# Re-budgeted on-chip buffers in the DLRM tower: three-deep bilinear PSUM ring, six-slot products, 24-slot xt ring, single sum, side and z buffers, with a re-timed side schedule and a streamed last tower

A Trainium2 kernel in raw Bass, reviewed for correctness before it was run.

## The reference

~~~python
import numpy as np
import jax
import jax.numpy as jnp
def _softmax(x, axis=-1):
    return jax.nn.softmax(x, axis=axis)
def _gelu(x):
    return jax.nn.gelu(x, approximate=True)
def _silu(x):
    return jax.nn.silu(x)
def _sigmoid(x):
    return jax.nn.sigmoid(x)
def _layernorm(x, axis=-1, eps=1e-05):
    m = jnp.mean(x, axis=axis, keepdims=True)
    v = jnp.var(x, axis=axis, keepdims=True)
    return (x - m) / jnp.sqrt(v + eps)
def _scatter_add(tgt, idx, src, axis=0):
    return tgt.at[idx].add(src)
def _segment_sum(src, seg, n):
    return jax.ops.segment_sum(src, seg, n)
kernel_name = 'mk_dlrm_tower_d1_rec_r8_ef8a60'
def setup_inputs(seed: int=0):
    np.random.seed(seed)
    _w = jnp.asarray
    def _rec_inputs():
        import jax
        import jax.numpy as jnp
        _tk = jax.random.key(seed)
        dense_ctx = jax.random.normal(jax.random.fold_in(_tk, 190), (2048, 16), jnp.float32)
        ids = jnp.stack([jax.random.randint(jax.random.fold_in(_tk, 200 + f), (2048,), 0, v, jnp.int32) for f, v in enumerate([125000, 12500, 12500, 1250, 1250, 125000, 12500, 12500, 1000, 125000, 12500, 12500, 1000, 1000, 1250, 12500, 1000, 12500, 1250, 1000, 1000, 1250, 1000, 1250, 1000, 1250, 1000, 1000, 1000, 1250, 1250, 1000])], axis=1)
        tbl_0 = 0.05 * jax.random.normal(jax.random.fold_in(_tk, 500 + 0), (125000, 64), jnp.float32)
        tbl_1 = 0.05 * jax.random.normal(jax.random.fold_in(_tk, 500 + 1), (12500, 64), jnp.float32)
        tbl_2 = 0.05 * jax.random.normal(jax.random.fold_in(_tk, 500 + 2), (12500, 64), jnp.float32)
        tbl_3 = 0.05 * jax.random.normal(jax.random.fold_in(_tk, 500 + 3), (1250, 64), jnp.float32)
        tbl_4 = 0.05 * jax.random.normal(jax.random.fold_in(_tk, 500 + 4), (1250, 64), jnp.float32)
        tbl_5 = 0.05 * jax.random.normal(jax.random.fold_in(_tk, 500 + 5), (125000, 64), jnp.float32)
        tbl_6 = 0.05 * jax.random.normal(jax.random.fold_in(_tk, 500 + 6), (12500, 64), jnp.float32)
        tbl_7 = 0.05 * jax.random.normal(jax.random.fold_in(_tk, 500 + 7), (12500, 64), jnp.float32)
        tbl_8 = 0.05 * jax.random.normal(jax.random.fold_in(_tk, 500 + 8), (1000, 64), jnp.float32)
        tbl_9 = 0.05 * jax.random.normal(jax.random.fold_in(_tk, 500 + 9), (125000, 64), jnp.float32)
        tbl_10 = 0.05 * jax.random.normal(jax.random.fold_in(_tk, 500 + 10), (12500, 64), jnp.float32)
        tbl_11 = 0.05 * jax.random.normal(jax.random.fold_in(_tk, 500 + 11), (12500, 64), jnp.float32)
        tbl_12 = 0.05 * jax.random.normal(jax.random.fold_in(_tk, 500 + 12), (1000, 64), jnp.float32)
        tbl_13 = 0.05 * jax.random.normal(jax.random.fold_in(_tk, 500 + 13), (1000, 64), jnp.float32)
        tbl_14 = 0.05 * jax.random.normal(jax.random.fold_in(_tk, 500 + 14), (1250, 64), jnp.float32)
        tbl_15 = 0.05 * jax.random.normal(jax.random.fold_in(_tk, 500 + 15), (12500, 64), jnp.float32)
        tbl_16 = 0.05 * jax.random.normal(jax.random.fold_in(_tk, 500 + 16), (1000, 64), jnp.float32)
        tbl_17 = 0.05 * jax.random.normal(jax.random.fold_in(_tk, 500 + 17), (12500, 64), jnp.float32)
        tbl_18 = 0.05 * jax.random.normal(jax.random.fold_in(_tk, 500 + 18), (1250, 64), jnp.float32)
        tbl_19 = 0.05 * jax.random.normal(jax.random.fold_in(_tk, 500 + 19), (1000, 64), jnp.float32)
        tbl_20 = 0.05 * jax.random.normal(jax.random.fold_in(_tk, 500 + 20), (1000, 64), jnp.float32)
        tbl_21 = 0.05 * jax.random.normal(jax.random.fold_in(_tk, 500 + 21), (1250, 64), jnp.float32)
        tbl_22 = 0.05 * jax.random.normal(jax.random.fold_in(_tk, 500 + 22), (1000, 64), jnp.float32)
        tbl_23 = 0.05 * jax.random.normal(jax.random.fold_in(_tk, 500 + 23), (1250, 64), jnp.float32)
        tbl_24 = 0.05 * jax.random.normal(jax.random.fold_in(_tk, 500 + 24), (1000, 64), jnp.float32)
        tbl_25 = 0.05 * jax.random.normal(jax.random.fold_in(_tk, 500 + 25), (1250, 64), jnp.float32)
        tbl_26 = 0.05 * jax.random.normal(jax.random.fold_in(_tk, 500 + 26), (1000, 64), jnp.float32)
        tbl_27 = 0.05 * jax.random.normal(jax.random.fold_in(_tk, 500 + 27), (1000, 64), jnp.float32)
        tbl_28 = 0.05 * jax.random.normal(jax.random.fold_in(_tk, 500 + 28), (1000, 64), jnp.float32)
        tbl_29 = 0.05 * jax.random.normal(jax.random.fold_in(_tk, 500 + 29), (1250, 64), jnp.float32)
        tbl_30 = 0.05 * jax.random.normal(jax.random.fold_in(_tk, 500 + 30), (1250, 64), jnp.float32)
        tbl_31 = 0.05 * jax.random.normal(jax.random.fold_in(_tk, 500 + 31), (1000, 64), jnp.float32)
        _rk = jax.random.fold_in(_tk, 7)
        W_top1 = 0.0441942 * jax.random.normal(jax.random.fold_in(_tk, 801), (512, 512), jnp.float32)
        W_top2 = 0.0441942 * jax.random.normal(jax.random.fold_in(_tk, 802), (512, 256), jnp.float32)
        W_top3 = 0.0625 * jax.random.normal(jax.random.fold_in(_tk, 803), (256, 1), jnp.float32)
        b_top1 = jnp.zeros((512,), jnp.float32)
        b_top2 = jnp.zeros((256,), jnp.float32)
        return (dense_ctx, ids, tbl_0, tbl_1, tbl_2, tbl_3, tbl_4, tbl_5, tbl_6, tbl_7, tbl_8, tbl_9, tbl_10, tbl_11, tbl_12, tbl_13, tbl_14, tbl_15, tbl_16, tbl_17, tbl_18, tbl_19, tbl_20, tbl_21, tbl_22, tbl_23, tbl_24, tbl_25, tbl_26, tbl_27, tbl_28, tbl_29, tbl_30, tbl_31, W_top1, b_top1, W_top2, b_top2, W_top3)
    dense_ctx, ids, tbl_0, tbl_1, tbl_2, tbl_3, tbl_4, tbl_5, tbl_6, tbl_7, tbl_8, tbl_9, tbl_10, tbl_11, tbl_12, tbl_13, tbl_14, tbl_15, tbl_16, tbl_17, tbl_18, tbl_19, tbl_20, tbl_21, tbl_22, tbl_23, tbl_24, tbl_25, tbl_26, tbl_27, tbl_28, tbl_29, tbl_30, tbl_31, W_top1, b_top1, W_top2, b_top2, W_top3 = _rec_inputs()
    def _L0_rec_setup():
        import jax, jax.numpy as jnp
        import numpy as np
        B, F, E = (512, 32, 64)
        P = F * (F - 1) // 2
        key = jax.random.key(seed)
        k1, k2 = jax.random.split(key)
        x = jax.random.normal(k1, (B, F, E), dtype=jnp.float32)
        kernel = jax.random.normal(k2, (E, P, E), dtype=jnp.float32) * 0.05
        return {'x': x, 'kernel': kernel}
    _L0_rec_all = _L0_rec_setup()
    _L0_rec_in = {k: v for k, v in _L0_rec_all.items() if k in ('kernel',)}
    del _L0_rec_all
    return {'dense_ctx': dense_ctx, 'ids': ids, 'tbl_0': tbl_0, 'tbl_1': tbl_1, 'tbl_2': tbl_2, 'tbl_3': tbl_3, 'tbl_4': tbl_4, 'tbl_5': tbl_5, 'tbl_6': tbl_6, 'tbl_7': tbl_7, 'tbl_8': tbl_8, 'tbl_9': tbl_9, 'tbl_10': tbl_10, 'tbl_11': tbl_11, 'tbl_12': tbl_12, 'tbl_13': tbl_13, 'tbl_14': tbl_14, 'tbl_15': tbl_15, 'tbl_16': tbl_16, 'tbl_17': tbl_17, 'tbl_18': tbl_18, 'tbl_19': tbl_19, 'tbl_20': tbl_20, 'tbl_21': tbl_21, 'tbl_22': tbl_22, 'tbl_23': tbl_23, 'tbl_24': tbl_24, 'tbl_25': tbl_25, 'tbl_26': tbl_26, 'tbl_27': tbl_27, 'tbl_28': tbl_28, 'tbl_29': tbl_29, 'tbl_30': tbl_30, 'tbl_31': tbl_31, 'W_top1': W_top1, 'b_top1': b_top1, 'W_top2': W_top2, 'b_top2': b_top2, 'W_top3': W_top3, 'L0_rec_kernel': _L0_rec_in['kernel']}
def reference(dense_ctx, ids, tbl_0, tbl_1, tbl_2, tbl_3, tbl_4, tbl_5, tbl_6, tbl_7, tbl_8, tbl_9, tbl_10, tbl_11, tbl_12, tbl_13, tbl_14, tbl_15, tbl_16, tbl_17, tbl_18, tbl_19, tbl_20, tbl_21, tbl_22, tbl_23, tbl_24, tbl_25, tbl_26, tbl_27, tbl_28, tbl_29, tbl_30, tbl_31, W_top1, b_top1, W_top2, b_top2, W_top3, L0_rec_kernel):
    import jax
    import jax.numpy as jnp
    def _L0_rec_ref(x, kernel):
        import jax, jax.numpy as jnp
        import numpy as np
        B, F, E = (512, 32, 64)
        P = F * (F - 1) // 2
        nf = x.shape[1]
        row_idx, col_idx = np.triu_indices(nf, k=1)
        p = x[:, row_idx, :]
        q = x[:, col_idx, :]
        kp = jnp.einsum('bpe,fpe,bpf->bp', p, kernel, q)
        return kp
    e = jnp.stack([tbl_0[ids[:, 0]], tbl_1[ids[:, 1]], tbl_2[ids[:, 2]], tbl_3[ids[:, 3]], tbl_4[ids[:, 4]], tbl_5[ids[:, 5]], tbl_6[ids[:, 6]], tbl_7[ids[:, 7]], tbl_8[ids[:, 8]], tbl_9[ids[:, 9]], tbl_10[ids[:, 10]], tbl_11[ids[:, 11]], tbl_12[ids[:, 12]], tbl_13[ids[:, 13]], tbl_14[ids[:, 14]], tbl_15[ids[:, 15]], tbl_16[ids[:, 16]], tbl_17[ids[:, 17]], tbl_18[ids[:, 18]], tbl_19[ids[:, 19]], tbl_20[ids[:, 20]], tbl_21[ids[:, 21]], tbl_22[ids[:, 22]], tbl_23[ids[:, 23]], tbl_24[ids[:, 24]], tbl_25[ids[:, 25]], tbl_26[ids[:, 26]], tbl_27[ids[:, 27]], tbl_28[ids[:, 28]], tbl_29[ids[:, 29]], tbl_30[ids[:, 30]], tbl_31[ids[:, 31]]], axis=1)
    z = _L0_rec_ref(e, L0_rec_kernel)
    z = z.reshape(z.shape[0], -1)
    h = jnp.concatenate([z, dense_ctx], axis=1)
    h = jnp.maximum(h @ W_top1 + b_top1, 0.0)
    h = jnp.maximum(h @ W_top2 + b_top2, 0.0)
    y = h @ W_top3
    return y
_drawn_inputs = setup_inputs
def setup_inputs(seed=0):
    import zlib
    import numpy as np
    out = dict(_drawn_inputs(seed))
    spreads = {'b_top1': (0.0, 0.1), 'b_top2': (0.0, 0.1)}
    factors = {'tbl_0': 6.413,
     'tbl_1': 5.931,
     'tbl_2': 5.79,
     'tbl_3': 5.841,
     'tbl_4': 4.74,
     'tbl_5': 6.029,
     'tbl_6': 5.631,
     'tbl_7': 5.011,
     'tbl_8': 5.646,
     'tbl_9': 5.807,
     'tbl_10': 5.564,
     'tbl_11': 5.427,
     'tbl_12': 5.258,
     'tbl_13': 5.173,
     'tbl_14': 5.735,
     'tbl_15': 5.652,
     'tbl_16': 5.334,
     'tbl_17': 5.952,
     'tbl_18': 5.013,
     'tbl_19': 5.405,
     'tbl_20': 5.226,
     'tbl_21': 5.622,
     'tbl_22': 5.976,
     'tbl_23': 5.897,
     'tbl_24': 5.938,
     'tbl_25': 5.478,
     'tbl_26': 5.614,
     'tbl_27': 5.534,
     'tbl_28': 5.855,
     'tbl_29': 5.589,
     'tbl_30': 5.66,
     'tbl_31': 6.04}
    for name, (base, spread) in spreads.items():
        noise = np.random.default_rng([zlib.crc32(name.encode()), seed]).standard_normal(out[name].shape)
        drawn = base * np.exp(spread * noise) if base else spread * noise
        out[name] = jnp.asarray(drawn.astype(out[name].dtype))
    for name, factor in factors.items():
        out[name] = (out[name] * factor).astype(out[name].dtype)
    return out
~~~

## The kernel before

This version passed the check below.

~~~python
from contextlib import ExitStack
import concourse.bass as bass
from concourse import mybir
F32 = mybir.dt.float32
I32 = mybir.dt.int32
ALU = mybir.AluOpType
ACT = mybir.ActivationFunctionType
B, F, E = 2048, 32, 64
DENSE, H1, H2 = 16, 512, 256
P = 128
N = 512
CHUNKS = B // N
TILES = N // P
PAIRS = F // 2
ROW_RING = 4
SPECIALS = PAIRS // 4
def duo_list():
    duos = []
    for q in range(1, PAIRS):
        own = [("block", s, q) for s in range(q)]
        if q % 4 == 3:
            at = len(own) if q < PAIRS - 1 else 8
            own.insert(at, ("special", q // 4, None))
        duos += own
    return duos
DUO = duo_list()
DUOS = len(DUO)
QUADS = DUOS // 2
FIRST_DUO = {q: DUO.index(("block", 0, q)) for q in range(1, PAIRS)}
SPECIAL_DUO = {u: DUO.index(("special", u, None)) for u in range(SPECIALS)}
Z_QUADS = P // 8
Z_BANKS = -(-QUADS // Z_QUADS)
SUM_ROWS = 2 * (QUADS - (Z_BANKS - 1) * Z_QUADS)
PIECES = [(0, 4)] + [(d, d + 8) for d in range(4, DUOS, 8)]
def field_pair(duo, bank, half):
    kind, s, q = duo
    if kind == "block":
        return 2 * q + bank, 2 * s + half
    a, b, c, d = range(4 * s, 4 * s + 4)
    if bank:
        return (2 * b + 1, 2 * b) if half else (2 * a + 1, 2 * a)
    return (2 * c, 2 * c + 1) if half else (2 * d, 2 * d + 1)
def z_rows():
    rows, dense = [], 0
    for kb in range(Z_BANKS):
        for r in range(P):
            column_tile, s, half = r // 32, r % 32 // 2, r % 2
            quad = kb * Z_QUADS + s
            if quad < QUADS:
                duo = DUO[2 * quad + column_tile // 2]
                rows.append(tuple(sorted(field_pair(duo, column_tile % 2, half))))
            else:
                rows.append(dense)
                dense += 1
    return rows
def side_schedule():
    before = {(c, d): [] for c in range(CHUNKS) for d in range(DUOS)}
    for c in range(CHUNKS):
        for q in range(PAIRS):
            if c == 0:
                at = 0 if q < 2 else max(0, min(FIRST_DUO[q] - 2, 30 + 6 * (q - 8) if q > 7 else DUOS))
                before[0, at - at % 2].append(("turn", 0, q))
            elif q < 8:
                d = 80 + 6 * q if c == 1 else 62 + 7 * q
                before[c - 1, d - d % 2].append(("turn", c, q))
            else:
                d = 4 + 7 * (q - 8)
                before[c, d - d % 2].append(("turn", c, q))
    for c in range(CHUNKS - 1):
        for n in range(4):
            before[c + 1, 6 + 6 * n].append(("layer1", c, n))
        for n in range(2):
            before[c + 1, 34 + 6 * n].append(("layer2", c, n))
        before[c + 1, 46].append(("layer3", c, 0))
    after = [("layer1", CHUNKS - 1, n) for n in range(4)] + [("layer2", CHUNKS - 1, n) for n in range(2)]
    after.append(("layer3", CHUNKS - 1, 0))
    return before, after
SIDE_BEFORE, SIDE_AFTER = side_schedule()
SIDE_ORDER = [job for c in range(CHUNKS) for d in range(DUOS) for job in SIDE_BEFORE[c, d]] + SIDE_AFTER
SIDE = {job: k for k, job in enumerate(SIDE_ORDER)}
def dlrm_tower(nc, ids, tables, pair_kernel, dense, w1, b1, w2, b2, w3, out):
    with ExitStack() as ctx:
        def psum(name, shape):
            return ctx.enter_context(nc.psum_tensor(name, shape, F32))
        def sem(name):
            return ctx.enter_context(nc.semaphore(name))
        def sb(name, shape, dt=F32):
            return ctx.enter_context(nc.sbuf_tensor(name, shape, dt))
        kernel_sb = sb("kernel_sb", [P, DUOS, 2 * E])
        xt = sb("xt", [P, 2, PAIRS, N])
        special = sb("special", [P, 2, 2, N])
        rows = sb("rows", [P, ROW_RING, TILES, 2, E])
        products = sb("products", [P, 4, 2, N])
        z_sb = sb("z_sb", [P, 2, Z_BANKS, N])
        w1_sb = sb("w1_sb", [P, 4, H1])
        w2_sb = sb("w2_sb", [P, 4, H2])
        w3_sb = sb("w3_sb", [P, 2, 32])
        b1_sb = sb("b1_sb", [P, 4])
        b2_sb = sb("b2_sb", [P, 2])
        h1_sb = sb("h1_sb", [P, 4, N])
        h2_sb = sb("h2_sb", [P, 2, N])
        y_sb = sb("y_sb", [P, N])
        idx = sb("idx", [P, CHUNKS, TILES, F], I32)
        identity = sb("identity", [P, P])
        selector = sb("selector", [P, 62])
        y_ps = [psum(f"y_ps{i}", [P, 2, N]) for i in range(2)]
        sum_ps = [psum(f"sum_ps{i}", [P, N]) for i in range(2)]
        side_ps = [psum(f"side_ps{i}", [P, N]) for i in range(2)]
        ids_landed = [sem(f"ids_landed{i}") for i in range(2)]
        rows_landed = [sem(f"rows_landed{i}") for i in range(ROW_RING)]
        identity_cleared = sem("identity_cleared")
        identity_made = sem("identity_made")
        selector_cleared = sem("selector_cleared")
        selector_made = sem("selector_made")
        kernel_landed = [sem(f"kernel_landed{i}") for i in range(len(PIECES))]
        weights_landed = sem("weights_landed")
        dense_landed = [sem(f"dense_landed{c}") for c in range(CHUNKS)]
        side_ready = sem("side_ready")
        side_kept = sem("side_kept")
        special_kept = sem("special_kept")
        duo_ready = sem("duo_ready")
        duo_multiplied = sem("duo_multiplied")
        quad_summed = sem("quad_summed")
        bank_kept = sem("bank_kept")
        out_written = sem("out_written")
        LAST_BANK = Z_BANKS - 1
        def banks_kept(c, kb):
            return c * (Z_BANKS + 3) + (kb + 1 if kb < LAST_BANK else Z_BANKS + 3)
        block = ctx.enter_context(nc.Block())
        @block.gpsimd
        def _(pool):
            nc.gpsimd.memset(identity[:], 0.0).then_inc(identity_cleared, 1)
            pool.wait_ge(identity_cleared, 1)
            nc.gpsimd.affine_select(out=identity[:], in_=identity[:], compare_op=ALU.not_equal, fill=1.0, base=0,
                                    pattern=[[-1, P]], channel_multiplier=1).then_inc(identity_made, 1)
            for c in range(CHUNKS):
                if c < 2:
                    pool.wait_ge(ids_landed[c], 16)
                for q in range(PAIRS):
                    slot = q % ROW_RING
                    if c or q >= ROW_RING:
                        before = c * PAIRS + q - ROW_RING
                        pool.wait_ge(side_ready, SIDE["turn", before // PAIRS, before % PAIRS] + 1)
                    for h in range(2):
                        j = 2 * q + h
                        for t in range(TILES):
                            pool.indirect_dma_start(rows[:, slot, t, h, :], None, tables[j],
                                                    bass.IndirectOffsetOnAxis(ap=idx[:, c, t, j:j + 1], axis=0)
                                                    ).then_inc(rows_landed[slot], 16)
        @block.sync
        def _(sp):
            sp.dma_start(idx[:, 0], ids[:, 0]).then_inc(ids_landed[0], 16)
            for p, (lo, hi) in enumerate(PIECES):
                sp.dma_start(kernel_sb[:, lo:hi, :], pair_kernel[:, lo:hi, :]).then_inc(kernel_landed[p], 16)
                if p == 3:
                    sp.dma_start(idx[:, 1:], ids[:, 1:]).then_inc(ids_landed[1], 16)
            for dst, src in ((w1_sb, w1), (w2_sb, w2), (w3_sb, w3), (b1_sb, b1), (b2_sb, b2)):
                sp.dma_start(dst[:], src).then_inc(weights_landed, 16)
            def place_dense(c):
                for g in range(4):
                    sp.dma_start(z_sb[32 * g + SUM_ROWS:32 * g + 32, c % 2, LAST_BANK, :],
                                 dense[4 * g:4 * g + 4, c * N:c * N + N]).then_inc(dense_landed[c], 16)
            place_dense(0)
            place_dense(1)
            for c in range(CHUNKS):
                if c + 2 < CHUNKS:
                    sp.wait_ge(side_ready, SIDE["layer1", c, 3] + 1)
                    place_dense(c + 2)
                sp.wait_ge(side_kept, SIDE["layer3", c, 0] + 1)
                sp.dma_start(out[:, c * N:c * N + N], y_sb[32 * c:32 * c + 1, :]).then_inc(out_written, 16)
            sp.wait_ge(out_written, CHUNKS * 16)
        @block.tensor
        def _(pe):
            def turn(c, q):
                k = SIDE["turn", c, q]
                pe.wait_ge(rows_landed[q % ROW_RING], (c * (PAIRS // ROW_RING) + q // ROW_RING + 1) * 2 * TILES * 16)
                if k >= 2:
                    pe.wait_ge(side_kept, k - 1)
                for t in range(TILES):
                    last = nc.tensor.transpose(side_ps[k % 2][:, t * P:(t + 1) * P],
                                               rows[:, q % ROW_RING, t].rearrange("p h e -> p (h e)"), identity[:])
                last.then_inc(side_ready, 1)
            def layer1(c, n):
                k = SIDE["layer1", c, n]
                if n == 0:
                    pe.wait_ge(bank_kept, banks_kept(c, LAST_BANK))
                    pe.wait_ge(dense_landed[c], 4 * 16)
                    if c == 0:
                        pe.wait_ge(weights_landed, 5 * 16)
                pe.wait_ge(side_kept, k - 1)
                for kb in range(4):
                    last = nc.tensor.matmul(side_ps[k % 2][:], w1_sb[:, kb, n * P:n * P + P], z_sb[:, c % 2, kb, :],
                                            start=(kb == 0), stop=(kb == 3))
                last.then_inc(side_ready, 1)
            def layer2(c, n):
                k = SIDE["layer2", c, n]
                pe.wait_ge(side_kept, max(k - 1, SIDE["layer1", c, 3] + 1))
                for kb in range(4):
                    last = nc.tensor.matmul(side_ps[k % 2][:], w2_sb[:, kb, n * P:n * P + P], h1_sb[:, kb, :],
                                            start=(kb == 0), stop=(kb == 3))
                last.then_inc(side_ready, 1)
            def layer3(c):
                k = SIDE["layer3", c, 0]
                pe.wait_ge(side_kept, max(k - 1, SIDE["layer2", c, 1] + 1))
                for kb in range(2):
                    last = nc.tensor.matmul(side_ps[k % 2][32 * c:32 * c + 32, :], w3_sb[:, kb, :], h2_sb[:, kb, :],
                                            start=(kb == 0), stop=(kb == 1))
                last.then_inc(side_ready, 1)
            def side(job):
                kind, c, n = job
                if kind == "turn":
                    turn(c, n)
                elif kind == "layer1":
                    layer1(c, n)
                elif kind == "layer2":
                    layer2(c, n)
                else:
                    layer3(c)
            def bilinear(c, d):
                g = c * DUOS + d
                if g >= 2:
                    pe.wait_ge(duo_multiplied, g - 1)
                kind, s, q = DUO[d]
                y, x = y_ps[g % 2], xt[:, c % 2]
                low, high = slice(0, E), slice(E, P)
                if kind == "block":
                    nc.tensor.matmul(y[:, 0, :], kernel_sb[low, d, :], x[low, q, :], start=True, stop=True)
                    last = nc.tensor.matmul(y[:, 1, :], kernel_sb[high, d, :], x[high, q, :], start=True, stop=True)
                else:
                    nc.tensor.matmul(y[low, 0, :], kernel_sb[low, d, low], x[low, 4 * s + 3, :], start=True, stop=True)
                    nc.tensor.matmul(y[low, 1, :], kernel_sb[high, d, low], x[high, 4 * s, :], start=True, stop=True)
                    nc.tensor.matmul(y[high, 0, :], kernel_sb[low, d, high], x[low, 4 * s + 2, :], start=True, stop=True)
                    last = nc.tensor.matmul(y[high, 1, :], kernel_sb[high, d, high], x[high, 4 * s + 1, :],
                                            start=True, stop=True)
                last.then_inc(duo_ready, 1)
            def add_up(c, quad):
                g = c * QUADS + quad
                pe.wait_ge(duo_multiplied, 2 * g + 2)
                kb, s = quad // Z_QUADS, quad % Z_QUADS
                if s == 0 and c * Z_BANKS + kb >= 2:
                    free = c * Z_BANKS + kb - 2
                    pe.wait_ge(bank_kept, banks_kept(free // Z_BANKS, free % Z_BANKS))
                for m in range(4):
                    last = nc.tensor.matmul(sum_ps[kb % 2][32 * m:32 * m + 32, :], selector[:, 30 - 2 * s:62 - 2 * s],
                                            products[:, (2 * g + m // 2) % 4, m % 2, :],
                                            start=(s == 0), stop=(s == Z_QUADS - 1 or quad == QUADS - 1))
                last.then_inc(quad_summed, 1)
            pe.wait_ge(identity_made, 1)
            pe.wait_ge(selector_made, 2)
            for c in range(CHUNKS):
                stored, pieces = 0, 0
                for d in range(DUOS):
                    for job in SIDE_BEFORE[c, d]:
                        side(job)
                    kind, s, q = DUO[d]
                    need = SIDE["turn", c, q if kind == "block" else 4 * s + 3] + 1
                    if need > stored:
                        stored = need
                        pe.wait_ge(side_kept, stored)
                    if c == 0 and pieces < len(PIECES) and PIECES[pieces][0] == d:
                        pe.wait_ge(kernel_landed[pieces], 16)
                        pieces += 1
                    bilinear(c, d)
                    if d % 2 and d > 2:
                        add_up(c, d // 2 - 1)
                    elif d == 1 and c:
                        add_up(c - 1, QUADS - 1)
            add_up(CHUNKS - 1, QUADS - 1)
            for job in SIDE_AFTER:
                side(job)
        @block.scalar
        def _(act):
            def copy(dst, src):
                return nc.scalar.activation(dst, src, ACT.Copy)
            def store(c, q):
                k = SIDE["turn", c, q]
                if c >= 2 and q == 0:
                    act.wait_ge(duo_multiplied, (c - 1) * DUOS)
                act.wait_ge(side_ready, k + 1)
                copy(xt[:, c % 2, q, :], side_ps[k % 2][:]).then_inc(side_kept, 1)
            def keep1(c, n):
                k = SIDE["layer1", c, n]
                if c == 0 and n == 0:
                    act.wait_ge(weights_landed, 5 * 16)
                act.wait_ge(side_ready, k + 1)
                nc.scalar.activation(h1_sb[:, n, :], side_ps[k % 2][:], ACT.Relu,
                                     bias=b1_sb[:, n:n + 1]).then_inc(side_kept, 1)
            def keep2(c, n):
                k = SIDE["layer2", c, n]
                act.wait_ge(side_ready, k + 1)
                nc.scalar.activation(h2_sb[:, n, :], side_ps[k % 2][:], ACT.Relu,
                                     bias=b2_sb[:, n:n + 1]).then_inc(side_kept, 1)
            def keep3(c):
                k = SIDE["layer3", c, 0]
                act.wait_ge(side_ready, k + 1)
                copy(y_sb[32 * c:32 * c + 32, :], side_ps[k % 2][32 * c:32 * c + 32, :]).then_inc(side_kept, 1)
            def keep(job):
                kind, c, n = job
                if kind == "turn":
                    store(c, n)
                elif kind == "layer1":
                    keep1(c, n)
                elif kind == "layer2":
                    keep2(c, n)
                else:
                    keep3(c)
            def special_slots(c, u):
                n = c * SPECIALS + u
                if n >= 2:
                    before = n - 2
                    act.wait_ge(duo_multiplied, before // SPECIALS * DUOS + SPECIAL_DUO[before % SPECIALS] + 1)
                act.wait_ge(side_kept, SIDE["turn", c, 4 * u + 3] + 1)
                low, high, x = slice(0, E), slice(E, P), xt[:, c % 2]
                copy(special[low, u % 2, 1, :], x[low, 4 * u, :]).then_inc(special_kept, 1)
                copy(special[high, u % 2, 1, :], x[low, 4 * u + 1, :]).then_inc(special_kept, 1)
                copy(special[high, u % 2, 0, :], x[high, 4 * u + 2, :]).then_inc(special_kept, 1)
                copy(special[low, u % 2, 0, :], x[high, 4 * u + 3, :]).then_inc(special_kept, 1)
            def copy_bank(c, kb):
                act.wait_ge(quad_summed, c * QUADS + min(Z_QUADS * (kb + 1), QUADS))
                if c >= 2 and kb == 0:
                    act.wait_ge(side_ready, SIDE["layer1", c - 2, 3] + 1)
                if kb < LAST_BANK:
                    copy(z_sb[:, c % 2, kb, :], sum_ps[kb % 2][:]).then_inc(bank_kept, 1)
                else:
                    for g in range(4):
                        part = slice(32 * g, 32 * g + SUM_ROWS)
                        copy(z_sb[part, c % 2, kb, :], sum_ps[kb % 2][part, :]).then_inc(bank_kept, 1)
            for c in range(CHUNKS):
                for d in range(DUOS):
                    for job in SIDE_BEFORE[c, d]:
                        keep(job)
                        if c == 0 and job[0] == "turn" and job[1] == 0 and job[2] % 4 == 3:
                            special_slots(0, job[2] // 4)
                    for u in range(SPECIALS):
                        if c and d == max(0, SPECIAL_DUO[u] - 14):
                            special_slots(c, u)
                    if d % 2 and d > 2 and (d // 2) % Z_QUADS == 0:
                        copy_bank(c, d // 2 // Z_QUADS - 1)
                    if d == 1 and c:
                        copy_bank(c - 1, LAST_BANK)
            copy_bank(CHUNKS - 1, LAST_BANK)
            for job in SIDE_AFTER:
                keep(job)
        @block.vector
        def _(dve):
            nc.vector.memset(selector[:], 0.0).then_inc(selector_cleared, 1)
            dve.wait_ge(selector_cleared, 1)
            nc.vector.memset(selector[0:E, 30:31], 1.0).then_inc(selector_made, 1)
            nc.vector.memset(selector[E:P, 31:32], 1.0).then_inc(selector_made, 1)
            for c in range(CHUNKS):
                for d in range(DUOS):
                    g = c * DUOS + d
                    if g >= 4:
                        dve.wait_ge(quad_summed, g // 2 - 1)
                    dve.wait_ge(duo_ready, g + 1)
                    kind, s, q = DUO[d]
                    if kind == "block":
                        by = xt[:, c % 2, s, :].unsqueeze(1).to_broadcast([P, 2, N])
                    else:
                        dve.wait_ge(special_kept, 4 * (c * SPECIALS + s + 1))
                        by = special[:, s % 2]
                    nc.vector.tensor_tensor(products[:, g % 4], y_ps[g % 2][:], by, ALU.mult).then_inc(duo_multiplied, 1)
def kernel(**inputs):
    import numpy as np
    import concourse.bacc as bacc
    from concourse.bass_utils import run_bass_kernel_spmd
    pair_number = {}
    for i in range(F):
        for j in range(i + 1, F):
            pair_number[i, j] = len(pair_number)
    ids = np.ascontiguousarray(np.asarray(inputs["ids"]).reshape(CHUNKS, TILES, P, F).transpose(2, 0, 1, 3))
    by_pair = np.asarray(inputs["L0_rec_kernel"]).transpose(1, 0, 2)
    pair_kernel = np.empty((2, E, DUOS, 2, E), np.float32)
    for d, duo in enumerate(DUO):
        for bank in range(2):
            for half in range(2):
                moving, by = field_pair(duo, bank, half)
                own = by_pair[pair_number[by, moving]] if by < moving else by_pair[pair_number[moving, by]].T
                pair_kernel[bank, :, d, half, :] = own
    pair_kernel = pair_kernel.reshape(P, DUOS, 2 * E)
    pairs = len(pair_number)
    w1_rows = [pair_number[r] if isinstance(r, tuple) else pairs + r for r in z_rows()]
    w1 = np.ascontiguousarray(np.asarray(inputs["W_top1"])[w1_rows].reshape(4, P, H1).transpose(1, 0, 2))
    w2 = np.ascontiguousarray(np.asarray(inputs["W_top2"]).reshape(4, P, H2).transpose(1, 0, 2))
    w3 = np.ascontiguousarray(np.broadcast_to(np.asarray(inputs["W_top3"]).reshape(2, P).T[:, :, None], (P, 2, 32)))
    b1 = np.ascontiguousarray(np.asarray(inputs["b_top1"]).reshape(4, P).T)
    b2 = np.ascontiguousarray(np.asarray(inputs["b_top2"]).reshape(2, P).T)
    dense = np.ascontiguousarray(np.asarray(inputs["dense_ctx"]).T)
    arrays = {"ids": ids, "pair_kernel": pair_kernel, "dense": dense, "w1": w1, "b1": b1, "w2": w2, "b2": b2, "w3": w3}
    for f in range(F):
        arrays[f"tbl_{f}"] = np.ascontiguousarray(inputs[f"tbl_{f}"])
    nc = bacc.Bacc("TRN2", target_bir_lowering=False, num_devices=1)
    ap = {n: nc.dram_tensor(n + "_dram", a.shape, mybir.dt.from_np(a.dtype), kind="ExternalInput").ap()
          for n, a in arrays.items()}
    out = nc.dram_tensor("out_dram", (1, B), F32, kind="ExternalOutput").ap()
    dlrm_tower(nc, ap["ids"], [ap[f"tbl_{f}"] for f in range(F)], ap["pair_kernel"], ap["dense"], ap["w1"], ap["b1"],
               ap["w2"], ap["b2"], ap["w3"], out)
    r = run_bass_kernel_spmd(nc, [{n + "_dram": a for n, a in arrays.items()}], core_ids=[0])
    return r.results[0]["out_dram"].reshape(B, 1)
~~~

## The change

The change gives the bilinear results a third pair of PSUM banks and the products six slots, so that TensorE and VectorE can run further apart. It pays for the banks by reducing the sum and side buffers to one bank each, and it saves SBUF with a 24-slot `xt` ring and one `z_sb` instead of two. Quad sums are issued two at a time after every fourth duo, and side jobs are moved to just behind those sums so that the single side bank is free when they come. The last chunk's tower uses the idle `y_ps` banks and starts layer 1 before the last z bank is ready.

~~~diff
--- before.py
+++ after.py
@@ -12,8 +12,11 @@
 CHUNKS = B // N
 TILES = N // P
 PAIRS = F // 2
 ROW_RING = 4
+XT_RING = 24
+Y_RING = 3
+PRODUCT_RING = 6
 SPECIALS = PAIRS // 4
 def duo_list():
     duos = []
     for q in range(1, PAIRS):
@@ -52,27 +55,29 @@
             else:
                 rows.append(dense)
                 dense += 1
     return rows
+def quads_after(d):
+    return (d // 2 - 2, d // 2 - 1) if d % 4 == 1 else ()
+def after_sums(d):
+    return d - (d - 2) % 4
 def side_schedule():
     before = {(c, d): [] for c in range(CHUNKS) for d in range(DUOS)}
     for c in range(CHUNKS):
         for q in range(PAIRS):
             if c == 0:
-                at = 0 if q < 2 else max(0, min(FIRST_DUO[q] - 2, 30 + 6 * (q - 8) if q > 7 else DUOS))
-                before[0, at - at % 2].append(("turn", 0, q))
+                at = 0 if q < 2 else FIRST_DUO[q] if q < 7 else after_sums(min(FIRST_DUO[q] - 4, 30 + 6 * (q - 8)))
+                before[0, at].append(("turn", 0, q))
             elif q < 8:
-                d = 80 + 6 * q if c == 1 else 62 + 7 * q
-                before[c - 1, d - d % 2].append(("turn", c, q))
+                before[c - 1, after_sums(82 + 6 * q if c == 1 else 66 + 7 * q)].append(("turn", c, q))
             else:
-                d = 4 + 7 * (q - 8)
-                before[c, d - d % 2].append(("turn", c, q))
+                before[c, after_sums(6 + 7 * (q - 8))].append(("turn", c, q))
     for c in range(CHUNKS - 1):
         for n in range(4):
-            before[c + 1, 6 + 6 * n].append(("layer1", c, n))
+            before[c + 1, after_sums(10 + 8 * n)].append(("layer1", c, n))
         for n in range(2):
-            before[c + 1, 34 + 6 * n].append(("layer2", c, n))
-        before[c + 1, 46].append(("layer3", c, 0))
+            before[c + 1, after_sums(44 + 8 * n)].append(("layer2", c, n))
+        before[c + 1, after_sums(60)].append(("layer3", c, 0))
     after = [("layer1", CHUNKS - 1, n) for n in range(4)] + [("layer2", CHUNKS - 1, n) for n in range(2)]
     after.append(("layer3", CHUNKS - 1, 0))
     return before, after
 SIDE_BEFORE, SIDE_AFTER = side_schedule()
@@ -86,13 +91,13 @@
             return ctx.enter_context(nc.semaphore(name))
         def sb(name, shape, dt=F32):
             return ctx.enter_context(nc.sbuf_tensor(name, shape, dt))
         kernel_sb = sb("kernel_sb", [P, DUOS, 2 * E])
-        xt = sb("xt", [P, 2, PAIRS, N])
+        xt = sb("xt", [P, XT_RING, N])
         special = sb("special", [P, 2, 2, N])
         rows = sb("rows", [P, ROW_RING, TILES, 2, E])
-        products = sb("products", [P, 4, 2, N])
-        z_sb = sb("z_sb", [P, 2, Z_BANKS, N])
+        products = sb("products", [P, PRODUCT_RING, 2, N])
+        z_sb = sb("z_sb", [P, Z_BANKS, N])
         w1_sb = sb("w1_sb", [P, 4, H1])
         w2_sb = sb("w2_sb", [P, 4, H2])
         w3_sb = sb("w3_sb", [P, 2, 32])
         b1_sb = sb("b1_sb", [P, 4])
@@ -102,11 +107,11 @@
         y_sb = sb("y_sb", [P, N])
         idx = sb("idx", [P, CHUNKS, TILES, F], I32)
         identity = sb("identity", [P, P])
         selector = sb("selector", [P, 62])
-        y_ps = [psum(f"y_ps{i}", [P, 2, N]) for i in range(2)]
-        sum_ps = [psum(f"sum_ps{i}", [P, N]) for i in range(2)]
-        side_ps = [psum(f"side_ps{i}", [P, N]) for i in range(2)]
+        y_ps = [psum(f"y_ps{i}", [P, 2, N]) for i in range(Y_RING)]
+        sum_ps = psum("sum_ps", [P, N])
+        side_ps = psum("side_ps", [P, N])
         ids_landed = [sem(f"ids_landed{i}") for i in range(2)]
         rows_landed = [sem(f"rows_landed{i}") for i in range(ROW_RING)]
         identity_cleared = sem("identity_cleared")
         identity_made = sem("identity_made")
@@ -123,8 +128,14 @@
         quad_summed = sem("quad_summed")
         bank_kept = sem("bank_kept")
         out_written = sem("out_written")
         LAST_BANK = Z_BANKS - 1
+        def x_of(c, q):
+            return xt[:, (c * PAIRS + q) % XT_RING]
+        def tower_bank(c, layer, n):
+            if c < CHUNKS - 1 or layer == 3:
+                return side_ps[:]
+            return y_ps[n // 2][:, n % 2] if layer == 1 else y_ps[2][:, n]
         def banks_kept(c, kb):
             return c * (Z_BANKS + 3) + (kb + 1 if kb < LAST_BANK else Z_BANKS + 3)
         block = ctx.enter_context(nc.Block())
         @block.gpsimd
@@ -157,54 +168,74 @@
             for dst, src in ((w1_sb, w1), (w2_sb, w2), (w3_sb, w3), (b1_sb, b1), (b2_sb, b2)):
                 sp.dma_start(dst[:], src).then_inc(weights_landed, 16)
             def place_dense(c):
                 for g in range(4):
-                    sp.dma_start(z_sb[32 * g + SUM_ROWS:32 * g + 32, c % 2, LAST_BANK, :],
+                    sp.dma_start(z_sb[32 * g + SUM_ROWS:32 * g + 32, LAST_BANK, :],
                                  dense[4 * g:4 * g + 4, c * N:c * N + N]).then_inc(dense_landed[c], 16)
             place_dense(0)
-            place_dense(1)
             for c in range(CHUNKS):
-                if c + 2 < CHUNKS:
+                if c + 1 < CHUNKS:
                     sp.wait_ge(side_ready, SIDE["layer1", c, 3] + 1)
-                    place_dense(c + 2)
+                    place_dense(c + 1)
                 sp.wait_ge(side_kept, SIDE["layer3", c, 0] + 1)
                 sp.dma_start(out[:, c * N:c * N + N], y_sb[32 * c:32 * c + 1, :]).then_inc(out_written, 16)
             sp.wait_ge(out_written, CHUNKS * 16)
         @block.tensor
         def _(pe):
             def turn(c, q):
                 k = SIDE["turn", c, q]
                 pe.wait_ge(rows_landed[q % ROW_RING], (c * (PAIRS // ROW_RING) + q // ROW_RING + 1) * 2 * TILES * 16)
-                if k >= 2:
-                    pe.wait_ge(side_kept, k - 1)
+                if k:
+                    pe.wait_ge(side_kept, k)
                 for t in range(TILES):
-                    last = nc.tensor.transpose(side_ps[k % 2][:, t * P:(t + 1) * P],
+                    last = nc.tensor.transpose(side_ps[:, t * P:(t + 1) * P],
                                                rows[:, q % ROW_RING, t].rearrange("p h e -> p (h e)"), identity[:])
                 last.then_inc(side_ready, 1)
             def layer1(c, n):
-                k = SIDE["layer1", c, n]
                 if n == 0:
                     pe.wait_ge(bank_kept, banks_kept(c, LAST_BANK))
                     pe.wait_ge(dense_landed[c], 4 * 16)
                     if c == 0:
                         pe.wait_ge(weights_landed, 5 * 16)
-                pe.wait_ge(side_kept, k - 1)
+                pe.wait_ge(side_kept, SIDE["layer1", c, n])
                 for kb in range(4):
-                    last = nc.tensor.matmul(side_ps[k % 2][:], w1_sb[:, kb, n * P:n * P + P], z_sb[:, c % 2, kb, :],
+                    last = nc.tensor.matmul(tower_bank(c, 1, n), w1_sb[:, kb, n * P:n * P + P], z_sb[:, kb, :],
                                             start=(kb == 0), stop=(kb == 3))
                 last.then_inc(side_ready, 1)
             def layer2(c, n):
-                k = SIDE["layer2", c, n]
-                pe.wait_ge(side_kept, max(k - 1, SIDE["layer1", c, 3] + 1))
+                pe.wait_ge(side_kept, SIDE["layer2", c, n])
                 for kb in range(4):
-                    last = nc.tensor.matmul(side_ps[k % 2][:], w2_sb[:, kb, n * P:n * P + P], h1_sb[:, kb, :],
+                    last = nc.tensor.matmul(tower_bank(c, 2, n), w2_sb[:, kb, n * P:n * P + P], h1_sb[:, kb, :],
                                             start=(kb == 0), stop=(kb == 3))
                 last.then_inc(side_ready, 1)
             def layer3(c):
-                k = SIDE["layer3", c, 0]
-                pe.wait_ge(side_kept, max(k - 1, SIDE["layer2", c, 1] + 1))
+                pe.wait_ge(side_kept, SIDE["layer3", c, 0])
                 for kb in range(2):
-                    last = nc.tensor.matmul(side_ps[k % 2][32 * c:32 * c + 32, :], w3_sb[:, kb, :], h2_sb[:, kb, :],
+                    last = nc.tensor.matmul(tower_bank(c, 3, 0)[32 * c:32 * c + 32, :], w3_sb[:, kb, :], h2_sb[:, kb, :],
+                                            start=(kb == 0), stop=(kb == 1))
+                last.then_inc(side_ready, 1)
+            def last_tower(c):
+                pe.wait_ge(side_kept, SIDE["layer1", c, 0])
+                pe.wait_ge(bank_kept, banks_kept(c, LAST_BANK - 1))
+                for n in range(4):
+                    for kb in range(LAST_BANK):
+                        nc.tensor.matmul(tower_bank(c, 1, n), w1_sb[:, kb, n * P:n * P + P], z_sb[:, kb, :],
+                                         start=(kb == 0), stop=False)
+                pe.wait_ge(bank_kept, banks_kept(c, LAST_BANK))
+                pe.wait_ge(dense_landed[c], 4 * 16)
+                for n in range(4):
+                    nc.tensor.matmul(tower_bank(c, 1, n), w1_sb[:, LAST_BANK, n * P:n * P + P], z_sb[:, LAST_BANK, :],
+                                     start=False, stop=True).then_inc(side_ready, 1)
+                for kb in range(4):
+                    pe.wait_ge(side_kept, SIDE["layer1", c, kb] + 1)
+                    for n in range(2):
+                        last = nc.tensor.matmul(tower_bank(c, 2, n), w2_sb[:, kb, n * P:n * P + P], h1_sb[:, kb, :],
+                                                start=(kb == 0), stop=(kb == 3))
+                        if kb == 3:
+                            last.then_inc(side_ready, 1)
+                for kb in range(2):
+                    pe.wait_ge(side_kept, SIDE["layer2", c, kb] + 1)
+                    last = nc.tensor.matmul(tower_bank(c, 3, 0)[32 * c:32 * c + 32, :], w3_sb[:, kb, :], h2_sb[:, kb, :],
                                             start=(kb == 0), stop=(kb == 1))
                 last.then_inc(side_ready, 1)
             def side(job):
                 kind, c, n = job
@@ -217,33 +248,33 @@
                 else:
                     layer3(c)
             def bilinear(c, d):
                 g = c * DUOS + d
-                if g >= 2:
-                    pe.wait_ge(duo_multiplied, g - 1)
+                if g >= Y_RING:
+                    pe.wait_ge(duo_multiplied, g - Y_RING + 1)
                 kind, s, q = DUO[d]
-                y, x = y_ps[g % 2], xt[:, c % 2]
+                y = y_ps[g % Y_RING]
                 low, high = slice(0, E), slice(E, P)
                 if kind == "block":
-                    nc.tensor.matmul(y[:, 0, :], kernel_sb[low, d, :], x[low, q, :], start=True, stop=True)
-                    last = nc.tensor.matmul(y[:, 1, :], kernel_sb[high, d, :], x[high, q, :], start=True, stop=True)
+                    nc.tensor.matmul(y[:, 0, :], kernel_sb[low, d, :], x_of(c, q)[low, :], start=True, stop=True)
+                    last = nc.tensor.matmul(y[:, 1, :], kernel_sb[high, d, :], x_of(c, q)[high, :], start=True, stop=True)
                 else:
-                    nc.tensor.matmul(y[low, 0, :], kernel_sb[low, d, low], x[low, 4 * s + 3, :], start=True, stop=True)
-                    nc.tensor.matmul(y[low, 1, :], kernel_sb[high, d, low], x[high, 4 * s, :], start=True, stop=True)
-                    nc.tensor.matmul(y[high, 0, :], kernel_sb[low, d, high], x[low, 4 * s + 2, :], start=True, stop=True)
-                    last = nc.tensor.matmul(y[high, 1, :], kernel_sb[high, d, high], x[high, 4 * s + 1, :],
+                    nc.tensor.matmul(y[low, 0, :], kernel_sb[low, d, low], x_of(c, 4 * s + 3)[low, :], start=True, stop=True)
+                    nc.tensor.matmul(y[low, 1, :], kernel_sb[high, d, low], x_of(c, 4 * s)[high, :], start=True, stop=True)
+                    nc.tensor.matmul(y[high, 0, :], kernel_sb[low, d, high], x_of(c, 4 * s + 2)[low, :], start=True, stop=True)
+                    last = nc.tensor.matmul(y[high, 1, :], kernel_sb[high, d, high], x_of(c, 4 * s + 1)[high, :],
                                             start=True, stop=True)
                 last.then_inc(duo_ready, 1)
             def add_up(c, quad):
                 g = c * QUADS + quad
                 pe.wait_ge(duo_multiplied, 2 * g + 2)
                 kb, s = quad // Z_QUADS, quad % Z_QUADS
-                if s == 0 and c * Z_BANKS + kb >= 2:
-                    free = c * Z_BANKS + kb - 2
+                if s == 0 and c * Z_BANKS + kb >= 1:
+                    free = c * Z_BANKS + kb - 1
                     pe.wait_ge(bank_kept, banks_kept(free // Z_BANKS, free % Z_BANKS))
                 for m in range(4):
-                    last = nc.tensor.matmul(sum_ps[kb % 2][32 * m:32 * m + 32, :], selector[:, 30 - 2 * s:62 - 2 * s],
-                                            products[:, (2 * g + m // 2) % 4, m % 2, :],
+                    last = nc.tensor.matmul(sum_ps[32 * m:32 * m + 32, :], selector[:, 30 - 2 * s:62 - 2 * s],
+                                            products[:, (2 * g + m // 2) % PRODUCT_RING, m % 2, :],
                                             start=(s == 0), stop=(s == Z_QUADS - 1 or quad == QUADS - 1))
                 last.then_inc(quad_summed, 1)
             pe.wait_ge(identity_made, 1)
             pe.wait_ge(selector_made, 2)
@@ -260,41 +291,42 @@
                     if c == 0 and pieces < len(PIECES) and PIECES[pieces][0] == d:
                         pe.wait_ge(kernel_landed[pieces], 16)
                         pieces += 1
                     bilinear(c, d)
-                    if d % 2 and d > 2:
-                        add_up(c, d // 2 - 1)
-                    elif d == 1 and c:
-                        add_up(c - 1, QUADS - 1)
+                    for quad in quads_after(d):
+                        if quad >= 0:
+                            add_up(c, quad)
+                        elif c:
+                            add_up(c - 1, QUADS + quad)
+            add_up(CHUNKS - 1, QUADS - 2)
             add_up(CHUNKS - 1, QUADS - 1)
-            for job in SIDE_AFTER:
-                side(job)
+            last_tower(CHUNKS - 1)
         @block.scalar
         def _(act):
             def copy(dst, src):
                 return nc.scalar.activation(dst, src, ACT.Copy)
             def store(c, q):
                 k = SIDE["turn", c, q]
-                if c >= 2 and q == 0:
-                    act.wait_ge(duo_multiplied, (c - 1) * DUOS)
+                if c * PAIRS + q >= XT_RING:
+                    act.wait_ge(duo_multiplied, ((c * PAIRS + q - XT_RING) // PAIRS + 1) * DUOS)
                 act.wait_ge(side_ready, k + 1)
-                copy(xt[:, c % 2, q, :], side_ps[k % 2][:]).then_inc(side_kept, 1)
+                copy(x_of(c, q), side_ps[:]).then_inc(side_kept, 1)
             def keep1(c, n):
                 k = SIDE["layer1", c, n]
                 if c == 0 and n == 0:
                     act.wait_ge(weights_landed, 5 * 16)
                 act.wait_ge(side_ready, k + 1)
-                nc.scalar.activation(h1_sb[:, n, :], side_ps[k % 2][:], ACT.Relu,
+                nc.scalar.activation(h1_sb[:, n, :], tower_bank(c, 1, n), ACT.Relu,
                                      bias=b1_sb[:, n:n + 1]).then_inc(side_kept, 1)
             def keep2(c, n):
                 k = SIDE["layer2", c, n]
                 act.wait_ge(side_ready, k + 1)
-                nc.scalar.activation(h2_sb[:, n, :], side_ps[k % 2][:], ACT.Relu,
+                nc.scalar.activation(h2_sb[:, n, :], tower_bank(c, 2, n), ACT.Relu,
                                      bias=b2_sb[:, n:n + 1]).then_inc(side_kept, 1)
             def keep3(c):
                 k = SIDE["layer3", c, 0]
                 act.wait_ge(side_ready, k + 1)
-                copy(y_sb[32 * c:32 * c + 32, :], side_ps[k % 2][32 * c:32 * c + 32, :]).then_inc(side_kept, 1)
+                copy(y_sb[32 * c:32 * c + 32, :], tower_bank(c, 3, 0)[32 * c:32 * c + 32, :]).then_inc(side_kept, 1)
             def keep(job):
                 kind, c, n = job
                 if kind == "turn":
                     store(c, n)
@@ -309,23 +341,23 @@
                 if n >= 2:
                     before = n - 2
                     act.wait_ge(duo_multiplied, before // SPECIALS * DUOS + SPECIAL_DUO[before % SPECIALS] + 1)
                 act.wait_ge(side_kept, SIDE["turn", c, 4 * u + 3] + 1)
-                low, high, x = slice(0, E), slice(E, P), xt[:, c % 2]
-                copy(special[low, u % 2, 1, :], x[low, 4 * u, :]).then_inc(special_kept, 1)
-                copy(special[high, u % 2, 1, :], x[low, 4 * u + 1, :]).then_inc(special_kept, 1)
-                copy(special[high, u % 2, 0, :], x[high, 4 * u + 2, :]).then_inc(special_kept, 1)
-                copy(special[low, u % 2, 0, :], x[high, 4 * u + 3, :]).then_inc(special_kept, 1)
+                low, high = slice(0, E), slice(E, P)
+                copy(special[low, u % 2, 1, :], x_of(c, 4 * u)[low, :]).then_inc(special_kept, 1)
+                copy(special[high, u % 2, 1, :], x_of(c, 4 * u + 1)[low, :]).then_inc(special_kept, 1)
+                copy(special[high, u % 2, 0, :], x_of(c, 4 * u + 2)[high, :]).then_inc(special_kept, 1)
+                copy(special[low, u % 2, 0, :], x_of(c, 4 * u + 3)[high, :]).then_inc(special_kept, 1)
             def copy_bank(c, kb):
                 act.wait_ge(quad_summed, c * QUADS + min(Z_QUADS * (kb + 1), QUADS))
-                if c >= 2 and kb == 0:
-                    act.wait_ge(side_ready, SIDE["layer1", c - 2, 3] + 1)
+                if c and kb == 0:
+                    act.wait_ge(side_ready, SIDE["layer1", c - 1, 3] + 1)
                 if kb < LAST_BANK:
-                    copy(z_sb[:, c % 2, kb, :], sum_ps[kb % 2][:]).then_inc(bank_kept, 1)
+                    copy(z_sb[:, kb, :], sum_ps[:]).then_inc(bank_kept, 1)
                 else:
                     for g in range(4):
                         part = slice(32 * g, 32 * g + SUM_ROWS)
-                        copy(z_sb[part, c % 2, kb, :], sum_ps[kb % 2][part, :]).then_inc(bank_kept, 1)
+                        copy(z_sb[part, kb, :], sum_ps[part, :]).then_inc(bank_kept, 1)
             for c in range(CHUNKS):
                 for d in range(DUOS):
                     for job in SIDE_BEFORE[c, d]:
                         keep(job)
@@ -333,12 +365,13 @@
                             special_slots(0, job[2] // 4)
                     for u in range(SPECIALS):
                         if c and d == max(0, SPECIAL_DUO[u] - 14):
                             special_slots(c, u)
-                    if d % 2 and d > 2 and (d // 2) % Z_QUADS == 0:
-                        copy_bank(c, d // 2 // Z_QUADS - 1)
-                    if d == 1 and c:
-                        copy_bank(c - 1, LAST_BANK)
+                    for quad in quads_after(d):
+                        if quad >= 0 and quad % Z_QUADS == Z_QUADS - 1:
+                            copy_bank(c, quad // Z_QUADS)
+                        elif quad == -1 and c:
+                            copy_bank(c - 1, LAST_BANK)
             copy_bank(CHUNKS - 1, LAST_BANK)
             for job in SIDE_AFTER:
                 keep(job)
         @block.vector
@@ -349,18 +382,18 @@
             nc.vector.memset(selector[E:P, 31:32], 1.0).then_inc(selector_made, 1)
             for c in range(CHUNKS):
                 for d in range(DUOS):
                     g = c * DUOS + d
-                    if g >= 4:
-                        dve.wait_ge(quad_summed, g // 2 - 1)
+                    if g >= PRODUCT_RING:
+                        dve.wait_ge(quad_summed, (g - PRODUCT_RING) // 2 + 1)
                     dve.wait_ge(duo_ready, g + 1)
                     kind, s, q = DUO[d]
                     if kind == "block":
-                        by = xt[:, c % 2, s, :].unsqueeze(1).to_broadcast([P, 2, N])
+                        by = x_of(c, s).unsqueeze(1).to_broadcast([P, 2, N])
                     else:
                         dve.wait_ge(special_kept, 4 * (c * SPECIALS + s + 1))
                         by = special[:, s % 2]
-                    nc.vector.tensor_tensor(products[:, g % 4], y_ps[g % 2][:], by, ALU.mult).then_inc(duo_multiplied, 1)
+                    nc.vector.tensor_tensor(products[:, g % PRODUCT_RING], y_ps[g % Y_RING][:], by, ALU.mult).then_inc(duo_multiplied, 1)
 def kernel(**inputs):
     import numpy as np
     import concourse.bacc as bacc
     from concourse.bass_utils import run_bass_kernel_spmd
~~~

## The check

The check is the build for the chip, then a run in the instruction-level simulator with its race detector on. The run must end, and the outputs must be finite and agree with the reference within bounds. The ways it can end:

A. it passes
B. a data race: two accesses to the same memory (SBUF, PSUM or DRAM) that nothing orders, a PSUM bank conflict among them
C. a semaphore race: a wait that different increments can meet, or an increment or clear that is not ordered with a wait and can change what the wait sees
D. deadlock or hang: instructions wait on each other for ever, whether the build finds the cycle, the simulator stops, or the run times out
E. NaN or inf turns up in an output or on the way
F. wrong values: finite, but they differ from the reference by more than the check allows
G. a read of memory that was never written or still holds another tile's data, or an access out of bounds
H. the build refuses the kernel: no space, an operand or instruction that the hardware rules do not allow, or a check of the builder such as low-precision accumulation
I. the chip stops the program with an error

## The review, before the run

Constants: DUOS = 124, QUADS = 62, Z_BANKS = 4, SUM_ROWS = 28.

**Capacity.** PSUM holds 3×2 `y_ps` banks, one `sum_ps` and one `side_ps`, which is exactly eight. SBUF comes to about 187 KiB per partition, less than before. Safe.

**y_ps.** Duo g waits `duo_multiplied >= g - 2`, so the previous user g-3 has been read. Safe.

**products.** VectorE waits `quad_summed >= (g - 6)//2 + 1`. For g=6 that is quad 0, which TensorE issues after d=5. For g=10 it is quad 2, issued after d=9. The reader's index `(2*g + m//2) % PRODUCT_RING` is the global duo. No race and no cycle.

**sum_ps.** `quads_after` covers every quad once: d=5 gives (0,1), d=121 gives (58,59), and 60 and 61 fall at d=1 of the next chunk or at the tail. A bank's first sum waits for the previous bank's copy. `banks_kept` counts 7 per chunk, matching 3+4 increments. Safe.

**xt ring.** Slot reuse from index 24 on waits for the whole chunk of the old user: (1,8) waits for 124 and (2,8) for 248. Those duos are issued before the waiting store is due. Every turn precedes its first bilinear (q=15 at d=70 or 54, against 108). Safe.

**special.** It is reused two apart behind `duo_multiplied`, and each needed turn is earlier in ScalarE's order. Safe.

**side_ps.** With one bank, job k on TensorE needs `side_kept >= k`, so every earlier job must already be copied out by ScalarE. This strict alternation must be checked against every other ScalarE wait.

**z_sb, the least trusted place.** It is now single. `copy_bank(c, 0)` overwrites what layer 1 of chunk c-1 reads, so it waits `act.wait_ge(side_ready, SIDE["layer1", c - 1, 3] + 1)`. The data order is right, but the program positions must allow it.

- ScalarE reaches `copy_bank(1, 0)` at d=33 of chunk 1, since `quads_after(33)` is (14, 15) and 15 % 16 is 15.
- `layer1(0, 3)` is placed at `after_sums(10 + 24)` = 34.
- `turn(1, 12)` is placed at `after_sums(6 + 28)` = 34 as well. Turns are appended in the first loop, so the list at (1, 34) is [turn(1,12), layer1(0,3)].

Job numbers: chunk 0 holds jobs 0 to 23. In chunk 1, d=6 is 24, d=10 is 25 and 26, d=18 is 27 and 28, and d=26 is 29 and 30. So turn(1,12) is 31 and layer1(0,3) is 32.

TensorE at d=34 runs turn 31, because `side_kept` has reached 31, and raises `side_ready` to 32. It then enters `layer1(0, 3)` and stops at `pe.wait_ge(side_kept, SIDE["layer1", c, n])`, which needs 32. Only ScalarE's `store(1, 12)` can supply that increment.

ScalarE's `store(1, 12)` comes at d=34, behind `copy_bank(1, 0)` at d=33. That copy waits for `side_ready >= 33`, which only layer1(0,3) can supply. Each engine runs its own stream in order, so neither wait can be met.

VectorE then starves on `duo_ready`. Sync waits on the same `side_ready` value before `place_dense(1)`, and the Pool queue waits on later turns. The old version had two z halves, waited on chunk c-2, and had layer 1 finished at d=24, so this edge did not exist.

**Earlier failures.** Up to chunk 1, d=33, every wait is supplied. `layer1(0,0)` at d=10 needs `bank_kept` 7, given by ScalarE at d=1. Gather slots wait for their turn before reuse. Each wait on a shared DMA semaphore asks for the full count. No race or unwritten read appears before the stall.

**Last tower.** Early layer-1 groups sit in separate `y_ps` banks, so the open accumulations do not clear each other's bits. The `y_ps` banks are free by then, because the final `add_up` waits for all 496 duos. It would be sound if reached.

**Numerics.** The fp32 arithmetic and the weight layouts are untouched.

Chances: A 3%, B 2%, C 1%, D 91%, E 0.5%, F 1%, G 0.5%, H 0.5%, I 0.5%.

Forecast: D

## The result

The version deadlocked.

~~~text
DeadlockException: Deadlock detected!
simulate(): machine quiescent with 42 timeline(s) still parked — deadlock:
  core 0 I-1685: parked on SemWait { wait: SyncWait { sync_type: semaphore, id: 131, ant_name: Some("side_ready"), wait_mode: sem_ge_imm, wait_value: Some(33), wait_reg: None }, receive_overhead_ns: 0 }
  core 0 I-2820: parked on DeviceAcquire { device: Engine { engine: PE, component: WAIT_STAGE }, role: OTHER, parts: DeviceParts { mask: 65535, mode: 0 } }
  core 0 I-2820: parked on SemWait { wait: SyncWait { sync_type: semaphore, id: 132, ant_name: Some("side_kept"), wait_mode: sem_ge_imm, wait_value: Some(32), wait_reg: None }, receive_overhead_ns: 29 }
  core 0 I-2821: parked on DeviceAcquire { device: Engine { engine: PE, component: WAIT_STAGE }, role: OTHER, parts: DeviceParts { mask: 65535, mode: 0 } }
  core 0 I-2822: parked on DeviceAcquire { device: Engine { engine: PE, component: WAIT_STAGE }, role: OTHER, parts: DeviceParts { mask: 65535, mode: 0 } }
  core 0 I-2823: parked on DeviceAcquire { device: Engine { engine: PE, component: WAIT_STAGE }, role: OTHER, parts: DeviceParts { mask: 65535, mode: 0 } }
  core 0 I-2825: parked on DeviceAcquire { device: Engine { engine: PE, component: WAIT_STAGE }, role: OTHER, parts: DeviceParts { mask: 65535, mode: 0 } }
  core 0 I-2826: parked on DeviceAcquire { device: Engine { engine: PE, component: WAIT_STAGE }, role: OTHER, parts: DeviceParts { mask: 65535, mode: 0 } }
  core 0 I-2828: parked on DeviceAcquire { device: Engine { engine: PE, component: WAIT_STAGE }, role: OTHER, parts: DeviceParts { mask: 65535, mode: 0 } }
  core 0 I-2829: parked on DeviceAcquire { device: Engine { engine: PE, component: WAIT_STAGE }, role: OTHER, parts: DeviceParts { mask: 65535, mode: 0 } }
  core 0 I-2831: parked on DeviceAcquire { device: Engine { engine: PE, component: ISSUE_QUEUE }, role: OTHER, parts: DeviceParts { mask: 65535, mode: 0 } }
  core 0 I-5201: parked on SemWait { wait: SyncWait { sync_type: semaphore, id: 131, ant_name: Some("side_ready"), wait_mode: sem_ge_imm, wait_value: Some(33), wait_reg: None }, receive_overhead_ns: 8 }
  core 0 I-5203: parked on DeviceAcquire { device: Engine { engine: Activation, component: WAIT_STAGE }, role: OTHER, parts: DeviceParts { mask: 65535, mode: 0 } }
  core 0 I-5935: parked on SemWait { wait: SyncWait { sync_type: semaphore, id: 134, ant_name: Some("duo_ready"), wait_mode: sem_ge_imm, wait_value: Some(159), wait_reg: None }, receive_overhead_ns: 7 }
[cut]
~~~

## The repair

A later version passed the same check. Against the failing version:

~~~diff
--- before.py
+++ after.py
@@ -73,9 +73,9 @@
                 before[c, after_sums(6 + 7 * (q - 8))].append(("turn", c, q))
     for c in range(CHUNKS - 1):
         for n in range(4):
-            before[c + 1, after_sums(10 + 8 * n)].append(("layer1", c, n))
+            before[c + 1, after_sums(10 + 6 * n)].append(("layer1", c, n))
         for n in range(2):
-            before[c + 1, after_sums(44 + 8 * n)].append(("layer2", c, n))
+            before[c + 1, after_sums(38 + 8 * n)].append(("layer2", c, n))
         before[c + 1, after_sums(60)].append(("layer3", c, 0))
     after = [("layer1", CHUNKS - 1, n) for n in range(4)] + [("layer2", CHUNKS - 1, n) for n in range(2)]
     after.append(("layer3", CHUNKS - 1, 0))
~~~

## Why

The fault is two program positions that do not agree once `z_sb` and `side_ps` have one buffer each: the change moved layer1(0,3) from d=24 to d=34, past the copy of bank 0, which stayed at d=33.

The lines that cause it:

- `act.wait_ge(side_ready, SIDE["layer1", c - 1, 3] + 1)` in `copy_bank`, for `kb == 0`
- `before[c + 1, after_sums(10 + 8 * n)].append(("layer1", c, n))`
- `before[c, after_sums(6 + 7 * (q - 8))].append(("turn", c, q))`
- `pe.wait_ge(side_kept, SIDE["layer1", c, n])`, which with one side bank asks that every earlier job be copied out

For n=3, `after_sums(34)` is 34. For q=12, `after_sums(34)` is also 34. Turns are appended first, so the list at (1, 34) is turn(1,12), then layer1(0,3).

Chunk 0 holds jobs 0 to 23. In chunk 1, d=6 holds job 24, and d=10, 18 and 26 hold two jobs each. So turn(1,12) is job 31 and layer1(0,3) is job 32.

Code order on ScalarE: `copy_bank(1, 0)` at d=33, because `quads_after(33)` is (14, 15). After it, at d=34, come `store(1, 12)` and `keep1(0, 3)`.

Code order on TensorE: quads 14 and 15 at d=33. After them, at d=34, come `turn(1, 12)`, then `layer1(0, 3)`, and only then the bilinear of duo 34.

TensorE runs turn 31, which brings `side_ready` to 32, and then waits in layer1(0,3) for `side_kept` 32. Only `store(1, 12)` gives that. ScalarE stands before that store, in `copy_bank(1, 0)`, waiting for `side_ready` 33, which only layer1(0,3) gives.

The report shows this. A `side_kept` wait of 32 is parked on PE. Two `side_ready` waits of 33 are parked, matching `copy_bank(1, 0)` and the Sync wait before `place_dense(1)`. `keep1(0, 3)` also asks for 33, but reaching it would have raised `side_kept` to 32. The `duo_ready` wait of 159 is g = 158 = 124 + 34, VectorE waiting for the duo behind the stuck layer.

The turn in between closes the cycle. By the code, layer1(0,3) standing first in the list would find its `side_kept` already met, and TensorE needs the bank copy only at d=37 for quad 16 (not run). Chunks 2 and 3 have the same list at d=34, so the cycle would return there (not run).

The repair's `after_sums(10 + 6 * n)` puts layer 1 at d = 10, 14, 22 and 26. TensorE issues layer1(0,3) at d=26, and ScalarE itself keeps it there, before `copy_bank(1, 0)` at d=33. The guard remains, and it is now always met by program order. This cures the cycle, for every chunk alike, and the repaired version passed.

Only the position of n=3 matters to the cycle; n=1 and n=2 move with the shared formula. The `layer2` line moves those jobs from d = 42 and 50 to 38 and 46. They stand behind layer1(0,3) in both versions, so that line has nothing to do with the deadlock. Its purpose is not settled, since no timing is shown. The list of parked timelines is cut, so the Pool queue's place is not shown.

## On a chip

It would hang a chip too: the two waits are real semaphore waits in in-order streams, and neither increment can come first. This rests on the code's order and on the Trainium skill's "Debugging Trainium Hangs", which lists unsatisfiable semaphore waits among the causes of kernel hangs and says they surface as an execution timeout. No run on a chip is shown.

## The review in hindsight

The review was right in letter, place and numbers. The deciding step was to accept that the data order of the `z_sb` guard was right and still ask where each engine reaches it: "The data order is right, but the program positions must allow it."

It then worked out both `after_sums` values, noticed that turn(1,12) and layer1(0,3) fall on the same d with the turn first, and numbered the jobs. Its predicted values of 33 for `side_ready` and 32 for `side_kept` are the ones in the report.

The statement that the last tower "would be sound if reached" is borne out as well: the repaired version leaves `last_tower` unchanged and passed. No real flaw shows. The review could have added that layer1(0,3) alone at d=34 would not have closed the cycle.

## What to carry to other kernels

When a buffer goes from two halves to one, the reuse guard moves from chunk c-2 to chunk c-1. Work out where each in-order engine reaches the new wait and where the other engine issues the increment, not only whether the data order is right. With a single shared PSUM bank guarded as here, each job after the first also waits for the copy-out of the job before it, so an unrelated job placed between can close a cycle. Where positions come from rounded formulas, evaluate them and list the jobs that share a slot in their append order.
